# A change to a kernel

A Trainium2 kernel in Tile. Each change is traced through the code before it is run; then its result is given, and at the end why.

## The inputs

From the reference program:

~~~python
kernel_name = 'mk_perceiver_d4_seqx_r4_c9b012'
~~~

The reference program's inputs, by name, type and shape:

~~~text
x: float32 [32, 32, 256]
ctx_768: float32 [32, 257, 192]
L0_xattn_Wq: float32 [256, 256]
L0_xattn_bq: float32 [256]
L0_xattn_Wk: float32 [192, 256]
L0_xattn_bk: float32 [256]
L0_xattn_Wv: float32 [192, 256]
L0_xattn_bv: float32 [256]
L0_xattn_Wo: float32 [256, 256]
L0_xattn_bo: float32 [256]
L0_attn_Wq: float32 [256, 256]
L0_attn_Wk: float32 [256, 256]
L0_attn_Wv: float32 [256, 256]
L0_attn_Wo: float32 [256, 256]
L0_attn_Wqp: float32 [256, 256]
L0_attn_Wkp: float32 [256, 256]
L0_attn_lambda_raw: float32 [16]
L0_ffn_gate_w: float32 [256, 8]
L0_ffn_gate_b: float32 [8]
L0_ffn_w1: float32 [8, 256, 1024]
L0_ffn_b1: float32 [8, 1024]
L0_ffn_w2: float32 [8, 1024, 256]
L0_ffn_b2: float32 [8, 256]
L1_xattn_Wq: float32 [256, 256]
L1_xattn_bq: float32 [256]
L1_xattn_Wk: float32 [192, 256]
L1_xattn_bk: float32 [256]
L1_xattn_Wv: float32 [192, 256]
L1_xattn_bv: float32 [256]
L1_xattn_Wo: float32 [256, 256]
L1_xattn_bo: float32 [256]
L1_attn_w_qkv: float32 [256, 768]
L1_attn_w_out: float32 [256, 256]
L1_attn_b_out: float32 [256]
L1_attn_gamma: float32 [256]
L1_attn_beta: float32 [256]
L1_ffn_gate: float32 [256, 16]
L1_ffn_W1: float32 [16, 256, 512]
L1_ffn_b1: float32 [16, 512]
L1_ffn_W2: float32 [16, 512, 256]
L1_ffn_b2: float32 [16, 256]
L2_xattn_Wq: float32 [256, 512]
L2_xattn_Wk: float32 [192, 512]
L2_xattn_Wv: float32 [192, 512]
L2_xattn_Wo: float32 [512, 256]
L2_xattn_bo: float32 [256]
L2_attn_attention_mask: int32 [4, 512]
L2_attn_ln_attn_g: float32 [256]
L2_attn_ln_attn_b: float32 [256]
L2_attn_Wq: float32 [256, 256]
L2_attn_bq: float32 [256]
L2_attn_Wk: float32 [256, 256]
L2_attn_bk: float32 [256]
L2_attn_Wv: float32 [256, 256]
L2_attn_bv: float32 [256]
L2_attn_ln_conv_g: float32 [256]
L2_attn_ln_conv_b: float32 [256]
L2_attn_conv_w: float32 [256, 64, 4]
L2_attn_conv_b: float32 [256]
L2_attn_ln_boom_g: float32 [256]
L2_attn_ln_boom_b: float32 [256]
L2_attn_Wb: float32 [1024, 256]
L2_attn_bb: float32 [1024]
L2_attn_Wu: float32 [256, 1024]
L2_attn_bu: float32 [256]
L2_ffn_Wr: float32 [256, 8]
L2_ffn_br: float32 [8]
L2_ffn_W1: float32 [8, 256, 256]
L2_ffn_b1: float32 [8, 256]
L2_ffn_W2: float32 [8, 256, 256]
L2_ffn_b2: float32 [8, 256]
L3_xattn_Wq: float32 [256, 256]
L3_xattn_bq: float32 [256]
L3_xattn_Wk: float32 [192, 256]
L3_xattn_bk: float32 [256]
L3_xattn_Wv: float32 [192, 256]
L3_xattn_bv: float32 [256]
L3_attn_Wq: float32 [256, 16, 16]
L3_attn_Wk: float32 [256, 16, 16]
L3_attn_Wv: float32 [256, 16, 16]
L3_attn_Wout: float32 [16, 16, 256]
L3_ffn_qw: float32 [256, 256]
L3_ffn_qb: float32 [256]
L3_ffn_kw: float32 [256, 64]
L3_ffn_kb: float32 [64]
L3_ffn_vw: float32 [256, 64]
L3_ffn_vb: float32 [64]
L3_ffn_ow: float32 [256, 256]
L3_ffn_ob: float32 [256]
L3_ffn_gate_w: float32 [256, 8]
L3_ffn_w1: float32 [8, 256, 512]
L3_ffn_w2: float32 [8, 512, 256]
L3_ffn_norm1_w: float32 [256]
L3_ffn_norm2_w: float32 [256]
~~~

## The kernel

This version passes the check below. Parts that the changes do not touch are left out, as marked.

~~~python
from contextlib import ExitStack
import concourse.bass as bass
import concourse.tile as tile
from concourse import mybir
from concourse.masks import make_identity
from concourse._compat import with_exitstack
F32 = mybir.dt.float32
U32 = mybir.dt.uint32
I32 = mybir.dt.int32
AF = mybir.ActivationFunctionType
ALU = mybir.AluOpType
AX = mybir.AxisListType
PSUM = bass.MemoryType.PSUM
P = 128
B, S, D = 32, 32, 256
NT = B * S // P
NH = 2
HT = NT // NH
DC = 192
LK = 257
# ... lines 21 to 32 left out
def _offsets(sizes):
    at, out = 0, {}
# ... lines 35 to 40 left out
class Kernel:
# ... lines 42 to 49 left out
        self.small = pool("small", bufs=4)
# ... lines 51 to 53 left out
        self.xg = self.t(dram, [MOST_ROWS, D], "xg")
        self.yg = self.t(dram, [MOST_ROWS, D], "yg")
    def t(self, pool, shape, tag, bufs=None):
        self.n += 1
        kw = {} if bufs is None else {"bufs": bufs}
        return pool.tile(list(shape), F32, tag=tag, name=f"{tag}_{self.n}", **kw)
    def tu(self, pool, shape, tag, bufs=None):
        self.n += 1
        return pool.tile(list(shape), U32, tag=tag, name=f"{tag}_{self.n}", bufs=bufs)
    def mm_ps(self):
        return self.t(self.ps_m, [P, 512], "mm")
    def sc_ps(self):
        return self.t(self.ps_s, [P, 2, 512], "sc")
    def tp_ps(self):
        return self.mm_ps()
    def mm(self, out, lhsT, rhs, start=True, stop=True):
        self.nc.tensor.matmul(out, lhsT, rhs, start=start, stop=stop)
    def copy(self, out, in_):
        self.flip ^= 1
        if self.flip:
            self.nc.vector.tensor_copy(out, in_)
        else:
            self.nc.scalar.copy(out, in_)
    def col(self, name, i):
        s = COL_AT[name].start + i
        return self.cols[:, s : s + 1]
    def cst(self, name):
        return self.consts[:, CONST_AT[name]]
# ... lines 82 to 99 left out
    def rsqrt(self, var, n, eps, scale=1.0):
# ... lines 101 to 106 left out
        for _ in range(3):
# ... lines 108 to 113 left out
        self.ident = self.t(self.const, [P, P], "ident")
        make_identity(nc, self.ident)
        self.ones = self.t(self.const, [P, P], "ones")
# ... lines 117 to 126 left out
        self.parity = self.t(self.const, [P, 2], "parity")
# ... lines 128 to 132 left out
        one = self.t(self.small, [P, S], "one32", 1)
# ... lines 134 to 138 left out
    def clear_places(self):
        z = self.t(self.act, [P, D], "h", 4)
        self.nc.gpsimd.memset(z, 0.0)
        for i in range(MOST_ROWS // (8 * P)):
            self.nc.sync.dma_start(self.xg[i * 8 * P : (i + 1) * 8 * P, :].rearrange("(p j) d -> p j d", j=8), z.unsqueeze(1).to_broadcast([P, 8, D]))
    def load_ctx(self):
        nc, a = self.nc, self.a
        self.ctxA = self.t(self.const, [P, B * LK], "ctxA")
        self.ctxB = self.t(self.const, [P, B // 2 * LK], "ctxB")
        self.lastA = self.t(self.const, [P, B], "lastA")
        self.lastB = self.t(self.const, [P, B // 2], "lastB")
        self.lastZ = self.t(self.const, [P, B], "lastZ")
        nc.gpsimd.memset(self.lastZ, 0.0)
        self.lastB64 = self.t(self.const, [64, B], "lastB64")
        n = 4 * LK
        for g in range(8):
            s = slice(g * n, (g + 1) * n)
            nc.scalar.dma_start(self.ctxA[:, s], a["ctxT"][0:P, s])
            rest = a["ctxT"][P:DC, s].rearrange("p (i o k) -> p o i k", o=2, k=LK)
            for odd in range(2):
                nc.scalar.dma_start(
                    self.ctxB[64 * odd : 64 * odd + 64, g * 2 * LK : (g + 1) * 2 * LK].rearrange("p (i k) -> p i k", k=LK), rest[:, odd]
                )
            for ctx, last, m in ((self.ctxA, self.lastA, 4), (self.ctxB, self.lastB, 2)):
                v = ctx.rearrange("p (b k) -> p b k", k=LK)[:, g * m : (g + 1) * m, :]
                by = last[:, g * m : (g + 1) * m]
                nc.vector.tensor_copy(by.unsqueeze(2), v[:, :, LK - 1 : LK])
                nc.vector.tensor_tensor(v, v, by.unsqueeze(2).to_broadcast([P, m, LK]), ALU.subtract)
            for odd in range(2):
                r = slice(64 * odd, 64 * odd + 64)
                nc.vector.tensor_copy(
                    self.lastZ[r, 4 * g : 4 * g + 4].rearrange("p (i o) -> p o i", o=2)[:, odd], self.lastB[r, 2 * g : 2 * g + 2]
                )
        for odd in range(2):
            nc.sync.dma_start(self.lastB64.rearrange("p (i o) -> p o i", o=2)[:, odd], self.lastB[64 * odd : 64 * odd + 64, :])
    def of_last(self, out, w, b0, b1, bias):
        for f in range(2):
            fs = slice(f * P, (f + 1) * P)
            ps = self.mm_ps()
            self.mm(ps[:, 0 : b1 - b0], w[:, 0, fs], self.lastA[:, b0:b1], True, False)
            self.mm(ps[:, 0 : b1 - b0], w[:, 1, fs], self.lastZ[:, b0:b1], False, True)
            self.nc.scalar.activation(out[:, f, b0:b1], ps[:, 0 : b1 - b0], AF.Identity, bias=self.col(bias, f))
    def transpose_tile(self, src, dst, c0, gb=None):
        nc = self.nc
        tp = self.tp_ps()
        for c in range(2):
            nc.tensor.transpose(tp[:, c * P : (c + 1) * P], src[:, c * P : (c + 1) * P], self.ident)
        if gb is None:
            self.copy(dst[:, :, c0 : c0 + P], tp[:, 0:256].rearrange("p (c t) -> p c t", c=2))
        else:
            for c in range(2):
                nc.vector.tensor_scalar(
                    dst[:, c, c0 : c0 + P], tp[:, c * P : (c + 1) * P], self.col(gb[0], c), self.col(gb[1], c), ALU.mult, ALU.add
                )
    def norm(self, src, dst=None):
        nc = self.nc
        mv = self.t(self.small, [P, HT, 2], "mv")
        for i in range(HT):
            st = self.t(self.small, [P, 6], "st")
            nc.vector.bn_stats(st, src[i])
            nc.vector.bn_aggr(mv[:, i, :], st)
        rstd = self.rsqrt(mv[:, :, 1], HT, EPS)
        out = []
        for i in range(HT):
            h = dst[i] if dst else self.t(self.act, [P, D], "h", 4)
            nc.vector.tensor_scalar(h, src[i], mv[:, i, 0:1], rstd[:, i : i + 1], ALU.subtract, ALU.mult)
            out.append(h)
        return out
    def norm_T(self, src, dst=None, gb=None):
        halves = []
        for hf in range(NH):
            hT = self.t(self.act, [P, 2, 512], "hT", 3)
            s = slice(hf * HT, (hf + 1) * HT)
            for i, h in enumerate(self.norm(src[s], dst[s] if dst else None)):
                self.transpose_tile(h, hT, i * P, gb)
            halves.append(hT)
        return halves
    def project_T(self, dst, hT, w, nc_out, bias=None, func=AF.Identity):
        for f in range(nc_out):
            ps = self.mm_ps()
            for c in range(2):
                self.mm(ps, w[:, c, f * P : (f + 1) * P], hT[:, c, :], c == 0, c == 1)
            if bias is None and func is AF.Identity:
                self.copy(dst[:, f, :], ps)
            elif bias is None:
                self.nc.scalar.activation(dst[:, f, :], ps, func)
            else:
                self.nc.scalar.activation(dst[:, f, :], ps, func, bias=self.col(bias, f))
    def project_out(self, aT, w, n_in):
        ps = self.mm_ps()
        for c in range(n_in):
            self.mm(ps[:, 0:D], aT(c), w[:, c, :], c == 0, c == n_in - 1)
        return ps[:, 0:D]
    def add_row(self, row):
        for i in range(NT):
            self.nc.gpsimd.tensor_tensor(self.x[i], self.x[i], row, ALU.add)
    def softmax_row(self, src, p, g, scale, mx, sm):
        self.nc.scalar.activation(p[:, g, :], src, AF.Exp, bias=mx[:, g : g + 1], scale=scale, accum_out=sm[:, g : g + 1])
    def xattn_heads(self, L, clip=None):
        nc, a, tc = self.nc, self.a, self.tc
        scale = 0.25
        pre = f"L{L}_xattn_"
        wq = self.load_w(a[pre + "Wq"])
        wk, wv = self.load_wc(a[pre + "Wk"]), self.load_wc(a[pre + "Wv"])
# ... lines 243 to 376 stand in the diff
        vmean = self.t(pool, [P, 2, B], "vmean", 1)
# ... lines 378 to 385 stand in the diff
                meanA = self.t(pool, [P, B], "meanA", 1)
                nc.vector.tensor_reduce(meanA, self.ctxA.rearrange("p (b k) -> p b k", k=LK), AX.X, ALU.add)
                meanB = self.t(pool, [P, B // 2], "meanB", 1)
                nc.vector.tensor_reduce(meanB, self.ctxB.rearrange("p (b k) -> p b k", k=LK), AX.X, ALU.add)
                for f in range(2):
                    fs = slice(f * P, (f + 1) * P)
                    ps = self.sc_ps()
                    for odd in range(2):
                        r = slice(odd * 64, odd * 64 + 64)
# ... lines 395 to 403 stand in the diff
                self.mm(ps[:, 0:1], self.ones, row)
                nc.vector.tensor_scalar(bad, ps[:, 0:1], float(B * 16 * S * LK) - 0.5, None, ALU.is_lt)
            for f in range(2):
                nc.vector.copy_predicated(
                    aT[:, f, :].rearrange("p (b q) -> p b q", q=S),
                    bad.bitcast(U32).unsqueeze(2).to_broadcast([P, 16, S]),
                    vmean[:, f, hf * 16 : hf * 16 + 16].unsqueeze(2).to_broadcast([P, 16, S]),
                )
        return {"clip": clip, "end": end}
    def turned(self, pool, wk, nf, tag):
        w = self.t(pool, [P, nf, DC], tag, 1)
        for f in range(nf):
            fs = slice(f * P, (f + 1) * P)
            tp = self.tp_ps()
            self.nc.tensor.transpose(tp[:, 0:P], wk[:, 0, fs], self.ident)
            self.nc.tensor.transpose(tp[:, P:DC], wk[0:64, 1, fs], self.ident[0:64, 0:64])
            self.copy(w[:, f, :], tp[:, 0:DC])
        return w
    def keys_rows(self, pool, i, bufs=2):
        nc = self.nc
        rows = self.t(pool, [P, 2, 2, DC], "rows", bufs)
        tp = self.tp_ps()
        for o in range(2):
            for j in range(2):
                k0 = (2 * i + o) * LK + j * P
                nc.tensor.transpose(tp[:, (2 * o + j) * P : (2 * o + j + 1) * P], self.ctxA[:, k0 : k0 + P], self.ident)
        self.copy(rows[:, :, :, 0:P], tp.rearrange("p (o j d) -> p o j d", o=2, j=2))
        tp = self.tp_ps()
        for j in range(2):
            k0 = i * LK + j * P
            nc.tensor.transpose(tp[:, j * P : (j + 1) * P], self.ctxB[:, k0 : k0 + P], self.ident)
        self.copy(rows[:, :, :, P:DC], tp[:, 0:256].rearrange("p (j o d) -> p o j d", j=2, o=2))
        return rows
    def shifted(self, out, in_, by):
        self.flip ^= 1
        if self.flip:
            self.nc.vector.tensor_scalar(out, in_, by, None, ALU.add)
        else:
            self.nc.scalar.activation(out, in_, AF.Identity, bias=by)
    def xattn_turned(self):
        nc, a, tc = self.nc, self.a, self.tc
        pre = "L2_xattn_"
        scale = 64 ** -0.5
        NQ, BQ, TQ = 4, 8, 256
        bo = self.load_row(pre + "bo")
        with ExitStack() as st:
            pool = self.big = st.enter_context(tc.tile_pool(name="xa2", bufs=2))
            wq = self.load_w(a[pre + "Wq"], "e1", 2)
            wk = self.load_wc(a[pre + "Wk"], "e1", 2)
            wv = self.load_wc(a[pre + "Wv"], "e2", 2)
            wo = self.load_w(a[pre + "Wo"], "e2", 2)
            wkT = self.turned(pool, wk, 4, "wkT")
            hT = self.norm_T(self.x)
            self.add_row(bo)
            def queries(n):
                q = self.t(pool, [P, 4, TQ], "q", 1)
                ts = slice(n % 2 * TQ, n % 2 * TQ + TQ)
                for f in range(4):
                    if f % 2 == 0:
                        ps = self.mm_ps()
                    for c in range(2):
                        self.mm(ps[:, f % 2 * TQ : f % 2 * TQ + TQ], wq[:, c, f * P : (f + 1) * P], hT[n // 2][:, c, ts], c == 0, c == 1)
                    if f % 2 == 1:
                        self.copy(q[:, f - 1 : f + 1, :], ps.rearrange("p (f t) -> p f t", f=2))
                uA = self.t(pool, [P, BQ, 8, S], "uA", 2)
                uB = self.t(pool, [P, BQ // 2, 8, S], "uB", 2)
                for f in range(4):
                    ps = self.sc_ps()
                    heads = [slice(64 * e, 64 * e + 64) for e in range(2)]
                    for e, es in enumerate(heads):
                        self.mm(ps[:, e, 0:TQ], wkT[es, f, 0:P], q[es, f, :])
                    for o in range(2):
                        for e, es in enumerate(heads):
                            qs = q[es, f, :].rearrange("p (i o s) -> p o i s", o=2, s=S)[:, o]
                            self.mm(ps[64 * o : 64 * o + 64, e, TQ : TQ + P], wkT[es, f, P:DC], qs)
                    hs = slice(2 * f, 2 * f + 2)
                    self.copy(uA[:, :, hs, :].rearrange("p b e s -> p e b s"), ps[:, :, 0:TQ].rearrange("p e (b s) -> p e b s", s=S))
                    self.copy(uB[:, :, hs, :].rearrange("p b e s -> p e b s"), ps[:, :, TQ : TQ + P].rearrange("p e (b s) -> p e b s", s=S))
                return uA, uB
            def front(n, i, uA, uB):
                b0 = n * BQ + 2 * i
                scs = [self.sc_ps(), self.sc_ps()]
                for g in range(2):
                    gs = slice(4 * g, 4 * g + 4)
                    for o, sc in enumerate(scs):
                        self.mm(sc[:, g, 0:LK], uA[:, 2 * i + o, gs, :], self.ctxA[:, (b0 + o) * LK : (b0 + o + 1) * LK], True, False)
                    for o, sc in enumerate(scs):
                        r = slice(64 * o, 64 * o + 64)
                        self.mm(sc[:, g, 0:LK], uB[r, i, gs, :], self.ctxB[r, b0 // 2 * LK : (b0 // 2 + 1) * LK], False, True)
                out = []
                for sc in scs:
                    p = self.t(pool, [P, 2, LK], "p", 4)
                    mx = self.t(self.small, [P, 2], "mx")
                    sm = self.t(self.small, [P, 2], "sm")
                    nc.vector.reduce_max(mx, sc[:, :, 0:LK], axis=AX.X)
                    nc.vector.tensor_scalar(mx, mx, -scale, None, ALU.mult)
                    for g in range(2):
                        self.softmax_row(sc[:, g, 0:LK], p, g, scale, mx, sm)
                    nc.vector.reciprocal(sm, sm)
                    for g in range(2):
                        nc.vector.tensor_scalar(p[:, g, 0:256], p[:, g, 0:256], sm[:, g : g + 1], None, ALU.mult)
                    out.append(p)
                return out
            def back(n, i, uA, uB, ps_):
                b0 = n * BQ + 2 * i
                rows = self.keys_rows(pool, b0 // 2)
                pTs = []
                for p in ps_:
                    tp = self.tp_ps()
# ... lines 513 to 515 left out
                    pT = self.t(pool, [P, 2, 256], "pT", 2)
# ... lines 517 to 526 left out
                flat = lambda v: v.rearrange("p h s -> p (h s)")
# ... lines 528 to 530 left out
            def values(n, uA, uB):
                ps = self.sc_ps()
                for f in range(4):
                    for o in range(2):
                        r = slice(64 * o, 64 * o + 64)
                        for e in range(2):
                            h = 2 * f + e
                            out = ps[64 * e : 64 * e + 64, o, f * P : (f + 1) * P]
                            self.mm(out, wv[:, 0, h * 64 : h * 64 + 64], uA.rearrange("p (i o) h s -> p o i h s", o=2)[:, o, :, h, :], True, False)
                    for o in range(2):
                        r = slice(64 * o, 64 * o + 64)
                        for e in range(2):
                            h = 2 * f + e
                            out = ps[64 * e : 64 * e + 64, o, f * P : (f + 1) * P]
                            self.mm(out, wv[r, 1, h * 64 : h * 64 + 64], uB[r, :, h, :], False, True)
                oT = self.t(pool, [P, 4, TQ], "oT", 1)
                for o in range(2):
                    self.copy(
                        oT.rearrange("p f (i o s) -> p o f i s", o=2, s=S)[:, o], ps[:, o, :].rearrange("p (f i s) -> p f i s", f=4, s=S)
                    )
                for t in range(2):
                    self.onto_x(2 * n + t, self.project_out(lambda c: oT[:, c, t * P : (t + 1) * P], wo, 4))
            before = None
            for n in range(NQ):
                u = queries(n)
                for i in range(BQ // 2):
# ... lines 557 to 561 left out
                    before = (n, i, *u, p)
            back(*before)
            values(NQ - 1, *before[2:4])
    def xattn_one(self):
        nc, a, tc = self.nc, self.a, self.tc
        pre = "L3_xattn_"
        wq, wk, wv = self.load_w(a[pre + "Wq"]), self.load_wc(a[pre + "Wk"]), self.load_wc(a[pre + "Wv"])
        bv = self.load_row(pre + "bv")
        scale = D ** -0.5
        every = lambda v, o: v.rearrange("p (i o) -> p o i", o=2)[:, o]
        with ExitStack() as st:
            pool = st.enter_context(tc.tile_pool(name="xa3", bufs=2))
            wkT = self.turned(pool, wk, 2, "wkT")
            kb = self.t(pool, [P, 2, B], "kb", 1)
            for f in range(2):
                fs = slice(f * P, (f + 1) * P)
# ... lines 578 to 612 left out
            last = self.t(pool, [P, NT], "last", 1)
            nc.vector.tensor_copy(last, lastS[:, 0:NT])
            def front(i):
                sc = self.sc_ps()
                for k in range(2):
                    for b4 in range(4):
                        b = 4 * i + b4
                        u, ctx, c = ((uA, self.ctxA, b), (uB, self.ctxB, b // 2))[k]
                        self.mm(sc[b4 * S : b4 * S + S, 0, 0:LK], u[:, b * S : b * S + S], ctx[:, c * LK : (c + 1) * LK], k == 0, k == 1)
                rows = [self.keys_rows(pool, 2 * i + k, 4) for k in range(2)]
                p = self.t(pool, [P, 1, LK], "p", 2)
                mx = self.t(self.small, [P, 2], "mx")
                sm = self.t(self.small, [P, 2], "sm")
                s = last[:, i : i + 1]
                nc.vector.reduce_max(mx[:, 0:1], sc[:, 0, 0:LK], axis=AX.X)
                nc.vector.tensor_scalar(mx[:, 0:1], mx[:, 0:1], s, -scale, ALU.add, ALU.mult)
                nc.vector.scalar_tensor_tensor(mx[:, 0:1], s, scale, mx[:, 0:1], ALU.mult, ALU.add)
                self.softmax_row(sc[:, 0, 0:LK], p, 0, scale, mx, sm)
                nc.vector.reciprocal(sm[:, 0:1], sm[:, 0:1])
                return p, sm, rows
            def back(i, p, sm, rows):
                tp = self.tp_ps()
                for j in range(2):
                    nc.tensor.transpose(tp[:, j * P : (j + 1) * P], p[:, 0, j * P : (j + 1) * P], self.ident)
                pT = self.t(pool, [P, 2, P], "pT", 2)
# ... lines 638 to 645 left out
                tp = self.tp_ps()
# ... lines 647 to 660 left out
            before = None
            for i in range(NT):
# ... lines 663 to 665 left out
                before = got
            back(NT - 1, *before)
    def parted(self, dst, f, ps, bias=None, bias1=None):
        nc = self.nc
        src = ps.rearrange("p (b s) -> p b s", s=S)
        if bias is None:
            nc.vector.tensor_scalar(dst[:, f, :, 0, :], src, self.parity[:, 0:1], None, ALU.mult)
            nc.scalar.activation(dst[:, f, :, 1, :], src, AF.Copy, scale=self.parity[:, 1:2])
        else:
            nc.vector.tensor_scalar(dst[:, f, :, 0, :], src, bias, self.parity[:, 0:1], ALU.add, ALU.mult)
            nc.scalar.activation(dst[:, f, :, 1, :], src, AF.Identity, bias=bias1, scale=self.parity[:, 1:2])
    def attention(self, pool, wv, bv, wo, soften, causal, end):
        nc = self.nc
        quarter = [slice(32 * r, 32 * r + 32) for r in range(4)]
        def front(hf, i, parts, hT):
            ts = slice(i * P, (i + 1) * P)
            scs = [self.sc_ps(), self.sc_ps()]
# ... lines 683 to 704 left out
            pT = self.t(pool, [P, 512], "spT", 2)
            nc.vector.transpose(pT, p.rearrange("p h k -> p (h k)"))
            return hf * HT + i, v, pT
        def back(t, v, pT):
            scs = [self.sc_ps(), self.sc_ps()]
            for f in range(2):
                for r, rs in enumerate(quarter):
                    for b, bs in enumerate(quarter):
                        at = (2 * r + f) * 64
                        out = scs[b // 2][rs, b % 2, 0:P].rearrange("p (e f s) -> p f e s", e=2, f=2)[:, f]
                        self.mm(out, v[bs, f * P + 32 * r : f * P + 32 * r + 32], pT[bs, at : at + 64])
            oT = self.t(pool, [P, 2, P], "soT", 2)
            odd = self.parity[:, 1:2].bitcast(U32).unsqueeze(2).unsqueeze(3).to_broadcast([P, 2, 2, S])
            for k, sc in enumerate(scs):
                src = sc[:, :, 0:P].rearrange("p b (e f s) -> p e b f s", e=2, f=2)
                dst = oT.rearrange("p f (b s) -> p b f s", s=S)[:, 2 * k : 2 * k + 2]
                nc.scalar.copy(dst, src[:, 0])
                nc.vector.copy_predicated(dst, odd, src[:, 1])
            end(t, self.project_out(lambda c: oT[:, c, :], wo, 2))
        before = []
# ... lines 725 to 759 left out
    def l0_attn(self):
        nc, a, tc = self.nc, self.a, self.tc
        w = {n: self.load_w(a["L0_attn_" + n]) for n in ("Wq", "Wqp", "Wk", "Wkp", "Wv", "Wo")}
        hT = self.norm_T(self.x)
# ... lines 764 to 768 left out
        with ExitStack() as st:
            pool = st.enter_context(tc.tile_pool(name="sa0", bufs=1))
            W = [P, 2, 2, 512]
            def phases(hf):
                t = self.t(pool, W, "t", 1)
                th = self.t(pool, W, "th", 1)
                kt, kc, ks = (self.t(pool, [P, 2, 16, 2, S], n, 1) for n in ("kt", "kc", "ks"))
                qc, qs = (self.t(pool, [P, 2, 512], n, 1) for n in ("qc", "qs"))
                for n, (wt, wp) in enumerate((("Wq", "Wqp"), ("Wk", "Wkp"))):
                    for f in range(2):
                        fs = slice(f * P, (f + 1) * P)
# ... lines 780 to 875 left out
    def gates(self, hT, w, E, row=None):
        nc = self.nc
        lg = self.t(self.small, [P, NT, E], "lg", 1)
        for hf in range(NH):
# ... lines 880 to 892 left out
        W = [P, NT, E, E]
        other = lg.unsqueeze(2).to_broadcast(W)
        own = lg.unsqueeze(3).to_broadcast(W)
# ... lines 896 to 902 left out
        before = self.t(self.small, [P, NT, E], "top_n", 1)
        nc.vector.reduce_sum(before, gt, axis=AX.X)
        m = self.t(self.small, [P, NT, E], "top_m", 1)
        nc.vector.tensor_scalar(m, before, k - 0.5, None, ALU.is_lt)
        self.before = before
# ... lines 908 to 910 left out
        W = [P, NT, E]
        r = self.t(self.small, [P, NT], "wo_r", 1)
        nc.vector.reduce_max(r, lg, axis=AX.X)
# ... lines 914 to 921 left out
        nc.vector.reduce_sum(r, e, axis=AX.X)
# ... lines 923 to 927 left out
    def moe(self, pool, hT, E, H, w1, w2, b1, func, comb, acc, b2=None):
# ... lines 929 to 948 left out
        before = None
# ... lines 950 to 967 left out
        W = [P, NT, E]
        flat = lambda v: v.rearrange("p t e -> p (t e)")
        ps = self.mm_ps()
# ... lines 971 to 973 left out
        sums = self.t(self.small, [P, NT + 1, E], "sums", 1)
# ... lines 975 to 980 left out
    def places(self, pool, rank, comb, E, K, cap):
        nc = self.nc
        W, WK = [P, NT, E], [P, NT, K, E]
        seq = self.seq
        eid = seq[:, 0:E].unsqueeze(1).to_broadcast(W)
        held = self.t(pool, W, "pl_held", 1)
        nc.vector.tensor_scalar(held, rank, cap - 1.0, None, ALU.min)
        at = self.t(pool, W, "pl_at", 1)
# ... lines 989 to 999 left out
        for name, src in (("to", full), ("of", at), ("by", kept)):
# ... lines 1001 to 1010 left out
    def moe_rows(self, pool, h, E, H, K, cap, w1, w2, b1, func, m, comb, acc, b2=None):
# ... lines 1012 to 1014 left out
        to, of, by = self.places(pool, rank, comb, E, K, cap)
        rows = E * cap
# ... lines 1017 to 1058 left out
        before = None
# ... lines 1060 to 1108 left out
        nc.vector.reduce_max(top, total, axis=AX.X)
        flag = self.tu(self.small, [P, 1], "flag", 1)
        nc.vector.tensor_scalar(flag, top, cap + 0.5, None, ALU.is_gt)
        more = nc.values_load(flag[0:1, 0:1], min_val=0, max_val=1, skip_runtime_bounds_check_because="a comparison's result")
# ... lines 1113 to 1162 left out
        pre = "L2_attn_"
        wq, wk, wv = (self.load_w(a[pre + n]) for n in ("Wq", "Wk", "Wv"))
        rows = {n: self.load_row(pre + n) for n in ("conv_b", "bq", "bk", "bv", "bu")}
# ... lines 1166 to 1246 left out
        pre = "L3_ffn_"
        vb, ob, n1, n2 = (self.load_row(pre + n) for n in ("vb", "ob", "norm1_w", "norm2_w"))
# ... lines 1249 to 1294 left out
    k.xattn_heads(1, clip=1e4)
# ... lines 1296 to 1309 left out
    same = p[:, None] // S == p[None, :] // S
# ... lines 1311 to 1357 left out
~~~

## The check

Each version is built for the chip and then run in the instruction-level simulator with its race detector on. The run must end, and the outputs must be finite and agree with the reference within bounds. A version can fail by a data race, a semaphore race, a deadlock, NaN or inf, wrong values, a read of memory that it has not written, or a refusal by the build. The simulator fills memory that was never written with NaN and refuses most reads of bytes that still belong to an earlier tile. Tile gives a tile its slot at its first write; tiles of one tag take their slots in the order in which the code first writes them, while other ready work may be reordered; a deadlock over slots is found when the kernel is built. The race detector takes semaphore waits and drains, with what follows from them, as order. Queue order serves between TensorE's matmuls and transposes, except in the row-tile case below; on another engine it does not order a compute instruction's write after an earlier compute instruction's read, whatever the distance. It also counts as data races, when nothing orders them, two engines on one PSUM bank and 32-partition quadrant, reads included; two matmuls from different row tiles of one tiling mode into one bank and quadrant; and two Pool instructions in which different Q7 cores both read or both write the same 16 partitions, the cores being counted from each operand's start partition. A wait on an engine's compute instruction covers its earlier compute instructions. Most reads of SBUF or PSUM bytes last written under another tensor's name are refused, padding included.

## Change 1, to the kernel above

~~~diff
--- before.py
+++ after.py
@@ -243,134 +243,273 @@
         wo = self.load_w(a[pre + "Wo"])
         bo = self.load_row(pre + "bo")
         with ExitStack() as st:
-            pool = st.enter_context(tc.tile_pool(name=f"xa{L}", bufs=2))
+            outer = st.enter_context(tc.tile_pool(name=f"xo{L}", bufs=2))
             hT = self.norm_T(self.x)
             self.add_row(bo)
-            bq = self.t(pool, [P, 2, 2], "bq", 1)
+            aT = [self.t(outer, [P, 2, 512], "aT", 2) for _ in range(NH)]
+            bq = self.t(outer, [P, 2, 2], "bq", 1)
             at = COL_AT[pre + "bq"]
             nc.vector.tensor_tensor(
                 bq, self.cols[:, at].unsqueeze(2).to_broadcast([P, 2, 2]), self.parity.unsqueeze(1).to_broadcast([P, 2, 2]), ALU.mult
             )
-            qx, aT = [], []
-            for hf in range(NH):
-                q = self.t(pool, [P, 2, 16, 2, S], "qx", 2)
-                for f in range(2):
-                    ps = self.mm_ps()
-                    for c in range(2):
-                        self.mm(ps, wq[:, c, f * P : (f + 1) * P], hT[hf][:, c, :], c == 0, c == 1)
-                    self.parted(q, f, ps, self.col(pre + "bq", f), bq[:, f, 1:2])
-                qx.append(q)
-                aT.append(self.t(pool, [P, 2, 512], "aT", 2))
-            kb = self.t(pool, [P, 2, B], "kb", 1)
+            kb = self.t(outer, [P, 2, B], "kb", 1)
+            vb = self.t(outer, [P, 2, B], "vb", 1)
             self.of_last(kb, wk, 0, 8, pre + "bk")
-            vb = self.t(pool, [P, 2, B], "vb", 1)
-            guard = self.nan_guard(vb, wv, pool) if clip else None
-            def keys_values(i):
-                bs = (2 * i, 2 * i + 1)
-                rows = (slice(0, 64), slice(64, P))
-                kts = [self.t(pool, [P, 2, LK], "kt", 4) for _ in bs]
-                vs = [self.t(pool, [P, 2, D], "v", 4) for _ in bs]
-                for f in range(2):
-                    fs = slice(f * P, (f + 1) * P)
-                    pss = [self.mm_ps() for _ in bs]
-                    for b, ps in zip(bs, pss):
-                        self.mm(ps[:, 0:LK], wk[:, 0, fs], self.ctxA[:, b * LK : (b + 1) * LK], True, False)
-                    for r, ps in zip(rows, pss):
-                        self.mm(ps[:, 0:LK], wk[r, 1, fs], self.ctxB[r, i * LK : (i + 1) * LK], False, True)
-                    for b, ps, kt in zip(bs, pss, kts):
-                        nc.scalar.activation(kt[:, f, :], ps[:, 0:LK], AF.Identity, bias=kb[:, f, b : b + 1])
-                pss = [self.mm_ps() for _ in bs]
-                for j in range(2):
-                    for b, ps in zip(bs, pss):
-                        k0 = b * LK + j * P
-                        self.mm(ps[:, j * D : (j + 1) * D], self.ctxA[:, k0 : k0 + P], wv[:, 0, :], True, False)
-                    for r, ps in zip(rows, pss):
-                        k0 = i * LK + j * P
-                        self.mm(ps[:, j * D : (j + 1) * D], self.ctxB[r, k0 : k0 + P], wv[r, 1, :], False, True)
-                for ps, v in zip(pss, vs):
-                    self.copy(v, ps.rearrange("p (j d) -> p j d", j=2))
-                return kts, vs
-            def front(b, kt):
-                q = qx[b // 16]
-                out = []
-                scs = [self.sc_ps(), self.sc_ps()]
-                for f in range(2):
-                    for r in range(4):
-                        rs = slice(32 * r, 32 * r + 32)
-                        self.mm(scs[r // 2][64 * f : 64 * f + 64, r % 2, 0:LK], q[rs, f, b % 16, :, :], kt[rs, f, :])
-                for k, sc in enumerate(scs):
-                    p = self.t(pool, [P, 2, LK], "p", 4)
-                    mx = self.t(self.small, [P, 2], "mx")
-                    sm = self.t(self.small, [P, 2], "sm")
-                    src = sc[:, :, 0:LK]
-                    if clip:
-                        src = guard["clip"](2 * b + k, src, p, clip / scale, mx)
-                    else:
-                        nc.vector.reduce_max(mx, src, axis=AX.X)
-                    nc.vector.tensor_scalar(mx, mx, -scale, None, ALU.mult)
-                    for g in range(2):
-                        self.softmax_row(src[:, g, :], p, g, scale, mx, sm)
-                    nc.vector.reciprocal(sm, sm)
-                    nc.vector.tensor_scalar(p[:, 0, 0:256], p[:, 0, 0:256], sm[:, 0:1], None, ALU.mult)
-                    nc.gpsimd.tensor_tensor(p[:, 1, 0:256], p[:, 1, 0:256], sm[:, 1:2].to_broadcast([P, 256]), ALU.mult)
-                    out.append(p)
-                return out
-            def back(b, ps_, v, o):
-                pT = self.t(pool, [P, 2, 4, P], "pT", 2)
-                for j in range(2):
-                    tp = self.tp_ps()
-                    for r in range(4):
-                        nc.tensor.transpose(tp[:, r * P : (r + 1) * P], ps_[r // 2][:, r % 2, j * P : (j + 1) * P], self.ident)
-                    self.copy(pT[:, j], tp.rearrange("p (r t) -> p r t", r=4))
-                for f in range(2):
-                    for j in range(2):
-                        for r in range(4):
-                            rs = slice(32 * r, 32 * r + 32)
-                            out = o[rs, (b % 2 * 2 + f) * 64 : (b % 2 * 2 + f + 1) * 64]
-                            self.mm(out, v[:, j, f * P + 32 * r : f * P + 32 * r + 32], pT[:, j, r, f * 64 : f * 64 + 64], j == 0, j == 1)
-            def own(i, o):
-                src = o[:, 0:256].rearrange("p (b f e s) -> p e f b s", b=2, f=2, e=2)
-                tmp = self.t(pool, [P, 2, 2, S], "own", 2)
-                dst = aT[i // 8].rearrange("p f (b s) -> p f b s", s=S)[:, :, i % 8 * 2 : i % 8 * 2 + 2, :]
-                for f in range(2):
-                    nc.vector.tensor_scalar(tmp[:, f], src[:, 0, f], self.parity[:, 0:1], None, ALU.mult)
-                    nc.vector.scalar_tensor_tensor(dst[:, f], src[:, 1, f], self.parity[:, 1:2], tmp[:, f], ALU.mult, ALU.add)
+            def queries(pool):
+                qx = []
+                for hf in range(NH):
+                    q = self.t(pool, [P, 2, 16, 2, S], "qx", 2)
+                    for f in range(2):
+                        ps = self.mm_ps()
+                        for c in range(2):
+                            self.mm(ps, wq[:, c, f * P : (f + 1) * P], hT[hf][:, c, :], c == 0, c == 1)
+                        self.parted(q, f, ps, self.col(pre + "bq", f), bq[:, f, 1:2])
+                    qx.append(q)
+                return qx
             def project(hf):
-                if hf == 0:
-                    self.of_last(vb, wv, 0, B, self.value_bias(L))
                 v = aT[hf].rearrange("p f (b s) -> p f b s", s=S)
                 for f in range(2):
                     nc.vector.tensor_tensor(
                         v[:, f], v[:, f], vb[:, f, hf * 16 : hf * 16 + 16].unsqueeze(2).to_broadcast([P, 16, S]), ALU.add
                     )
-                if guard:
-                    guard["end"](hf, aT[hf])
                 for i in range(HT):
                     self.onto_x(hf * HT + i, self.project_out(lambda c: aT[hf][:, c, i * P : (i + 1) * P], wo, 2))
-            before = None
-            for i in range(B // 2):
-                kts, vs = keys_values(i)
-                if i == 0:
-                    self.of_last(kb, wk, 8, B, pre + "bk")
-                for o2 in range(2):
-                    p = front(2 * i + o2, kts[o2])
-                    if before is not None:
-                        if before[0] % 2 == 0:
-                            o = self.mm_ps()
-                        back(*before, o)
-                        if before[0] % 2 == 1:
-                            own(i - 1, o)
-                            if i == B // 4 and not guard:
-                                project(0)
-                    before = (2 * i + o2, p, vs[o2])
-            back(*before, o)
-            own(B // 2 - 1, o)
-            if guard:
+            with tc.tile_pool(name=f"xa{L}", bufs=2) as pool:
+                qx = queries(pool)
+                W = [P, B // 2, 4, 2]
+                last, most, sums = (self.t(pool, W, n, 1) for n in ("last", "most", "sums"))
+                heads = self.t(pool, [P, 4], "heads", 1)
+                nc.vector.reduce_sum(heads, self.cst("hm16").rearrange("p (r e) -> p r e", e=2), axis=AX.X)
+                def last_scores(b0, b1):
+                    n = b1 - b0
+                    prod = self.t(pool, [P, 2, 16, 2, S], "prod", 1)
+                    for f in range(2):
+                        nc.gpsimd.tensor_tensor(
+                            prod[:, f, 0:n].rearrange("p b e s -> p b (e s)"),
+                            qx[b0 // 16][:, f, b0 % 16 : b0 % 16 + n].rearrange("p b e s -> p b (e s)"),
+                            kb[:, f, b0:b1].unsqueeze(2).to_broadcast([P, n, 2 * S]), ALU.mult,
+                        )
+                    ps = self.mm_ps()
+                    for b in range(n):
+                        for f in range(2):
+                            self.mm(ps[64 * f : 64 * f + 64, 4 * b : 4 * b + 4], prod[:, f, b, :, :], heads)
+                    nc.vector.tensor_scalar(
+                        last[:, b0 // 2 : b1 // 2].rearrange("p i r o -> p i o r"),
+                        ps[:, 0 : 4 * n].rearrange("p (i o r) -> p i o r", o=2, r=4), scale, None, ALU.mult,
+                    )
+                def keys(i):
+                    kt = self.t(pool, [P, 2, 2, 256], "kt", 2)
+                    pss = [self.mm_ps() for _ in range(2)]
+                    for f in range(2):
+                        fs, at = slice(f * P, (f + 1) * P), slice(f * 256, f * 256 + 256)
+                        for o, ps in enumerate(pss):
+                            k0 = (2 * i + o) * LK
+                            self.mm(ps[:, at], wk[:, 0, fs], self.ctxA[:, k0 : k0 + 256], True, False)
+                        for o, ps in enumerate(pss):
+                            r = slice(64 * o, 64 * o + 64)
+                            self.mm(ps[:, at], wk[r, 1, fs], self.ctxB[r, i * LK : i * LK + 256], False, True)
+                    for o, ps in enumerate(pss):
+                        nc.scalar.copy(kt[:, :, o], ps.rearrange("p (f k) -> p f k", f=2))
+                    return kt
+                def values(i):
+                    v = self.t(pool, [P, 2, 2, D], "v", 3)
+                    pss = [self.mm_ps() for _ in range(2)]
+                    for j in range(2):
+                        for o, ps in enumerate(pss):
+                            k0 = (2 * i + o) * LK + j * P
+                            self.mm(ps[:, j * D : (j + 1) * D], self.ctxA[:, k0 : k0 + P], wv[:, 0, :], True, False)
+                        for o, ps in enumerate(pss):
+                            r, k0 = slice(64 * o, 64 * o + 64), i * LK + j * P
+                            self.mm(ps[:, j * D : (j + 1) * D], self.ctxB[r, k0 : k0 + P], wv[r, 1, :], False, True)
+                    for o, ps in enumerate(pss):
+                        nc.vector.tensor_copy(v[:, o], ps.rearrange("p (j d) -> p j d", j=2))
+                    return v
+                def front(i, kt):
+                    scs = [self.sc_ps(), self.sc_ps()]
+                    for o in range(2):
+                        for f in range(2):
+                            for r in range(4):
+                                rs, b = slice(32 * r, 32 * r + 32), 2 * i + o
+                                self.mm(
+                                    scs[r // 2][64 * f : 64 * f + 64, r % 2, o * 256 : o * 256 + 256],
+                                    qx[b // 16][rs, f, b % 16, :, :], kt[rs, f, o, :],
+                                )
+                    out = []
+                    for k, sc in enumerate(scs):
+                        p = self.t(pool, [P, 2, 2, 256], "p", 4)
+                        less = self.t(self.small, [P, 2, 2], "less")
+                        src = sc.rearrange("p r (o k) -> p r o k", o=2)
+                        la, mx, sm = (v[:, i, 2 * k : 2 * k + 2, :] for v in (last, most, sums))
+                        nc.vector.reduce_max(mx, src, axis=AX.X)
+                        nc.vector.scalar_tensor_tensor(mx, mx, scale, la, ALU.mult, ALU.add)
+                        nc.vector.tensor_tensor(mx, mx, la, ALU.max)
+                        nc.vector.tensor_tensor(less, la, mx, ALU.subtract)
+                        for g in range(2):
+                            for o in range(2):
+                                nc.scalar.activation(
+                                    p[:, g, o, :], src[:, g, o, :], AF.Exp, bias=less[:, g, o : o + 1], scale=scale, accum_out=sm[:, g, o : o + 1]
+                                )
+                        nc.scalar.activation(less, less, AF.Exp)
+                        nc.vector.tensor_tensor(sm, sm, less, ALU.add)
+                        r = self.t(self.small, [P, 2, 2], "over")
+                        nc.vector.reciprocal(r, sm)
+                        for g, eng in enumerate((nc.vector, nc.gpsimd)):
+                            eng.tensor_tensor(p[:, g], p[:, g], r[:, g].unsqueeze(2).to_broadcast([P, 2, 256]), ALU.mult)
+                        out.append(p)
+                    return out
+                def back(i, o, ps_, v):
+                    pT = self.t(pool, [P, 2, 4, P], "pT", 2)
+                    for j in range(2):
+                        tp = self.tp_ps()
+                        for r in range(4):
+                            nc.tensor.transpose(tp[:, r * P : (r + 1) * P], ps_[r // 2][:, r % 2, o, j * P : (j + 1) * P], self.ident)
+                        self.copy(pT[:, j], tp.rearrange("p (r t) -> p r t", r=4))
+                    ps = self.mm_ps()
+                    for f in range(2):
+                        for j in range(2):
+                            for r in range(4):
+                                rs = slice(32 * r, 32 * r + 32)
+                                self.mm(
+                                    ps[rs, f * 64 : f * 64 + 64], v[:, o, j, f * P + 32 * r : f * P + 32 * r + 32],
+                                    pT[:, j, r, f * 64 : f * 64 + 64], j == 0, j == 1,
+                                )
+                    src = ps[:, 0:P].rearrange("p (f e s) -> p e f s", f=2, e=2)
+                    own = self.t(pool, [P, 2, S], "own", 2)
+                    b = 2 * i + o
+                    dst = aT[b // 16].rearrange("p f (b s) -> p f b s", s=S)[:, :, b % 16, :]
+                    nc.vector.tensor_scalar(own, src[:, 0], self.parity[:, 0:1], None, ALU.mult)
+                    nc.vector.scalar_tensor_tensor(dst, src[:, 1], self.parity[:, 1:2], own, ALU.mult, ALU.add)
+                last_scores(0, 8)
+                kt, v = keys(0), values(0)
+                before = None
+                for i in range(B // 2):
+                    p = front(i, kt)
+                    if i + 1 < B // 2:
+                        kt = keys(i + 1)
+                    if before:
+                        back(i - 1, 0, *before)
+                    before_v = v
+                    if i + 1 < B // 2:
+                        v = values(i + 1)
+                    if before:
+                        back(i - 1, 1, *before)
+                    before = (p, before_v)
+                    if i == 0:
+                        self.of_last(kb, wk, 8, B, pre + "bk")
+                        last_scores(8, 16)
+                        last_scores(16, B)
+                        self.of_last(vb, wv, 0, B, self.value_bias(L))
+                    if i == B // 4 and not clip:
+                        project(0)
+                for o in range(2):
+                    back(B // 2 - 1, o, *before)
+                if clip:
+                    good = self.t(self.small, [P, 4], "good", 1)
+                    junk = self.t(pool, [P, 128], "junk", 1)
+                    flat = lambda v: v.rearrange("p i r o -> p (i r o)")
+                    for n, (v, by, op) in enumerate(((most, clip, ALU.is_le), (most, 200.0 - clip, ALU.is_ge), (sums, 3e38, ALU.is_le))):
+                        nc.vector.tensor_scalar(junk, flat(v), by, 0.0, op, ALU.add, accum_out=good[:, n : n + 1])
+                    nc.vector.reduce_sum(good[:, 3:4], good[:, 0:3], axis=AX.X)
+                    ps = self.mm_ps()
+                    self.mm(ps[:, 0:1], self.ones, good[:, 3:4])
+                    flag = self.tu(self.small, [P, 1], "flag", 1)
+                    nc.vector.tensor_scalar(flag, ps[:, 0:1], 3.0 * P * 128 - 0.5, None, ALU.is_lt)
+            if clip:
+                again = nc.values_load(flag[0:1, 0:1], min_val=0, max_val=1, skip_runtime_bounds_check_because="a comparison's result")
+                with tc.If(again > 0), tc.tile_pool(name=f"xg{L}", bufs=2) as pool:
+                    self.xattn_guarded(pool, queries(pool), kb, wk, wv, aT, clip)
                 project(0)
             project(1)
+    def xattn_guarded(self, pool, qx, kb, wk, wv, aT, clip):
+        nc = self.nc
+        scale = 0.25
+        guard = self.nan_guard(wv, pool)
+        def keys_values(i):
+            bs = (2 * i, 2 * i + 1)
+            rows = (slice(0, 64), slice(64, P))
+            kts = [self.t(pool, [P, 2, LK], "kt", 4) for _ in bs]
+            vs = [self.t(pool, [P, 2, D], "v", 4) for _ in bs]
+            for f in range(2):
+                fs = slice(f * P, (f + 1) * P)
+                pss = [self.mm_ps() for _ in bs]
+                for b, ps in zip(bs, pss):
+                    self.mm(ps[:, 0:LK], wk[:, 0, fs], self.ctxA[:, b * LK : (b + 1) * LK], True, False)
+                for r, ps in zip(rows, pss):
+                    self.mm(ps[:, 0:LK], wk[r, 1, fs], self.ctxB[r, i * LK : (i + 1) * LK], False, True)
+                for b, ps, kt in zip(bs, pss, kts):
+                    nc.scalar.activation(kt[:, f, :], ps[:, 0:LK], AF.Identity, bias=kb[:, f, b : b + 1])
+            pss = [self.mm_ps() for _ in bs]
+            for j in range(2):
+                for b, ps in zip(bs, pss):
+                    k0 = b * LK + j * P
+                    self.mm(ps[:, j * D : (j + 1) * D], self.ctxA[:, k0 : k0 + P], wv[:, 0, :], True, False)
+                for r, ps in zip(rows, pss):
+                    k0 = i * LK + j * P
+                    self.mm(ps[:, j * D : (j + 1) * D], self.ctxB[r, k0 : k0 + P], wv[r, 1, :], False, True)
+            for ps, v in zip(pss, vs):
+                self.copy(v, ps.rearrange("p (j d) -> p j d", j=2))
+            return kts, vs
+        def front(b, kt):
+            q = qx[b // 16]
+            out = []
+            scs = [self.sc_ps(), self.sc_ps()]
+            for f in range(2):
+                for r in range(4):
+                    rs = slice(32 * r, 32 * r + 32)
+                    self.mm(scs[r // 2][64 * f : 64 * f + 64, r % 2, 0:LK], q[rs, f, b % 16, :, :], kt[rs, f, :])
+            for k, sc in enumerate(scs):
+                p = self.t(pool, [P, 2, LK], "p", 4)
+                mx = self.t(self.small, [P, 2], "mx")
+                sm = self.t(self.small, [P, 2], "sm")
+                src = sc[:, :, 0:LK]
+                src = guard["clip"](2 * b + k, src, p, clip / scale, mx)
+                nc.vector.tensor_scalar(mx, mx, -scale, None, ALU.mult)
+                for g in range(2):
+                    self.softmax_row(src[:, g, :], p, g, scale, mx, sm)
+                nc.vector.reciprocal(sm, sm)
+                nc.vector.tensor_scalar(p[:, 0, 0:256], p[:, 0, 0:256], sm[:, 0:1], None, ALU.mult)
+                nc.gpsimd.tensor_tensor(p[:, 1, 0:256], p[:, 1, 0:256], sm[:, 1:2].to_broadcast([P, 256]), ALU.mult)
+                out.append(p)
+            return out
+        def back(b, ps_, v, o):
+            pT = self.t(pool, [P, 2, 4, P], "pT", 2)
+            for j in range(2):
+                tp = self.tp_ps()
+                for r in range(4):
+                    nc.tensor.transpose(tp[:, r * P : (r + 1) * P], ps_[r // 2][:, r % 2, j * P : (j + 1) * P], self.ident)
+                self.copy(pT[:, j], tp.rearrange("p (r t) -> p r t", r=4))
+            for f in range(2):
+                for j in range(2):
+                    for r in range(4):
+                        rs = slice(32 * r, 32 * r + 32)
+                        out = o[rs, (b % 2 * 2 + f) * 64 : (b % 2 * 2 + f + 1) * 64]
+                        self.mm(out, v[:, j, f * P + 32 * r : f * P + 32 * r + 32], pT[:, j, r, f * 64 : f * 64 + 64], j == 0, j == 1)
+        def own(i, o):
+            src = o[:, 0:256].rearrange("p (b f e s) -> p e f b s", b=2, f=2, e=2)
+            tmp = self.t(pool, [P, 2, 2, S], "own", 2)
+            dst = aT[i // 8].rearrange("p f (b s) -> p f b s", s=S)[:, :, i % 8 * 2 : i % 8 * 2 + 2, :]
+            for f in range(2):
+                nc.vector.tensor_scalar(tmp[:, f], src[:, 0, f], self.parity[:, 0:1], None, ALU.mult)
+                nc.vector.scalar_tensor_tensor(dst[:, f], src[:, 1, f], self.parity[:, 1:2], tmp[:, f], ALU.mult, ALU.add)
+        before = None
+        for i in range(B // 2):
+            kts, vs = keys_values(i)
+            for o2 in range(2):
+                p = front(2 * i + o2, kts[o2])
+                if before is not None:
+                    if before[0] % 2 == 0:
+                        o = self.mm_ps()
+                    back(*before, o)
+                    if before[0] % 2 == 1:
+                        own(i - 1, o)
+                before = (2 * i + o2, p, vs[o2])
+        back(*before, o)
+        own(B // 2 - 1, o)
+        for hf in range(NH):
+            guard["end"](hf, aT[hf])
     def value_bias(self, L):
         return "L1_xattn_bv_" if L else "L0_xattn_bv"
-    def nan_guard(self, vb, wv, pool):
+    def nan_guard(self, wv, pool):
         nc = self.nc
         count = self.t(pool, [P, B * 2], "count", 1)
         bad = self.t(pool, [P, 1], "bad", 1)
@@ -378,8 +517,8 @@
         def clip(n, src, junk, most, mx):
             nc.vector.tensor_scalar(junk, src, float("inf"), 0.0, ALU.is_le, ALU.add, accum_out=count[:, n : n + 1])
             held = self.t(pool, [P, 2, LK], "held", 2)
-            for g in range(2):
-                nc.vector.tensor_scalar(held[:, g, :], src[:, g, :], most, -most, ALU.min, ALU.max, accum_out=mx[:, g : g + 1])
+            nc.vector.tensor_scalar(held, src, most, -most, ALU.min, ALU.max)
+            nc.vector.reduce_max(mx, held, axis=AX.X)
             return held
         def end(hf, aT):
             if hf == 0:
@@ -395,9 +534,7 @@
                         every = lambda v: v.rearrange("p (i o) -> p o i", o=2)[:, odd]
                         self.mm(ps[:, odd, 0:16], wv[:, 0, fs], every(meanA), True, False)
                         self.mm(ps[:, odd, 0:16], wv[r, 1, fs], meanB[r, :], False, True)
-                        nc.vector.scalar_tensor_tensor(
-                            every(vmean[:, f, :]), ps[:, odd, 0:16], 1.0 / LK, every(vb[:, f, :]), ALU.mult, ALU.add
-                        )
+                        nc.vector.tensor_scalar(every(vmean[:, f, :]), ps[:, odd, 0:16], 1.0 / LK, None, ALU.mult)
                 row = self.t(self.small, [P, 1], "row_n")
                 nc.vector.reduce_sum(row, count, axis=AX.X)
                 ps = self.mm_ps()
~~~

### Trace

1. The hunks.
- Hunk 1, `xattn_heads`: new pool `outer` holds aT, bq, kb, vb; an inner pool `xa{L}` holds qx, last, most, sums, heads, prod, kt [P,2,2,256] (2 slots), v [P,2,2,D] (3 slots), p (4), pT, own, junk. New `last_scores`, `keys`, `values`, `front`, `back`, a new loop order, new small tags less, over, good, flag, and a `tc.If` that calls `xattn_guarded` (the old body) in pool `xg{L}`. PSUM tags mm and sc.
- Same hunk, end: `nan_guard` loses its vb argument.
- Hunk 2: `clip` becomes one clamp plus `reduce_max`.
- Hunk 3: vmean no longer adds vb.

2. The last key. `load_ctx` subtracts column LK-1 from ctx, so the old kt equals wk·ctx + kb, and key 256 equals kb with value 0. A score is q·kt_new + q·kb. With la = scale·q·kb, mx = max(scale·max(src)+la, la), less = la − mx. The Exp computes exp(scale·src + less), and exp(less) is the term of key 256, added to sm. All exponents are at most 0. The algebra matches, provided `last` is right.

3. Layout of `last_scores`. In `front` the score rows are 64f + (e,s), the quadrant r is the contraction range, and column group r%2 of scs[r//2]. In `last_scores` lhsT `prod[:, f, b, :, :]` is [128, 64], the output is `ps[64f:64f+64, 4b:4b+4]`, the same rows. Column (i o r) = 4(2i+o)+r = 4b+r. For n=16 the columns end at 64. `last[:, i, 2k:2k+2, :]` is indexed (r,o), and src is "p r o k". These agree. Calls: (0,8) writes i 0..3, (8,16) uses b0%16=8 and writes i 4..7, (16,32) uses qx[1] and writes i 8..15. `front(0)` needs only the first call; the other two are traced at i==0, after `of_last(kb, wk, 8, B, ...)`. Each matmul is a single start/stop group and nothing accumulates, so cleared bits do no harm.

4. `heads`. It must be 1 where partition p lies in quadrant r. It is the sum of pairs of `cst("hm16")`; the definition of hm16 is left out. The shape needs 8 columns. Heads of 16 features give 8 per 128 partitions, and pairs of them give four groups of 32, which fits the shape [P,4]. The values cannot be confirmed from the printed lines.

5. Accumulation in `keys`. For f=0: start into pss[0][0:256], start into pss[1][0:256], then both accumulate. For f=1 the start clears the bank's bits after group f=0 has finished, and its data stays. The Trainium skill, "PSUM — Partial Sum Buffer", states that a first matmul clears bits and not data, and that different row tiles must not write one bank at once. The 64-row tiles r=0:64 and r=64:128 go to pss[0] and pss[1], different tiles, so each bank sees one 64-row tile only. `values` has the same structure with j in place of f. Each bank is evacuated by one engine: ScalarE for kt, VectorE for v.

6. Row tiles in `front`. Bank (scs[r//2], r%2) is fixed by r, which is also the row tile. o picks columns 0:256 or 256:512, and f picks quadrants 0-1 or 2-3. Every bank is written by one row tile, and all 512 columns on 128 partitions are written before `reduce_max`. VectorE and ScalarE both read sc; the Exp needs `less`, which follows the `reduce_max`, so the two reads are ordered.

7. `back`. All matmuls have K=128. For f=0, j=0 four starts go to four quadrants, j=1 accumulates; f=1 then starts on columns 64:128 after f=0 is complete. `ps[:, 0:P]` is fully written. dst is [P,2,S] at b%16, src[:, e] is (f,s): shapes agree. Each new VectorE operation reads one PSUM tensor at most.

8. Slots. p: `front(i)` writes two tiles; those of i−1 live until `back(i-1,1)`; `front(i+1)` reuses them afterwards. Four slots hold i−1 and i. v: at trip i, v(i−1), v(i), v(i+1) are live when `values(i+1)` precedes `back(i-1,1)`: three, and bufs is 3. Trip 1: back(0,·) gets before=(p0, v0), since `before_v = v` was taken before `values(1)`. Trip 15: no keys or values, back(14,·), then back(15,·) with v15. kt: kt(i+1) is written while kt(i) is read by `front(i)`: two. prod has one slot and is released after its matmuls. mm: `keys` holds two tiles at once, as `values` does; the ps_m slot count is left out, but `keys_values` needs two as well, and `back` no longer holds `o` across calls. less, over: two per `front`, four slots. No cycle appears.

9. `project(0)` without clip at i==8. aT[0] covers b 0..15, that is i 0..7; back(7,0) and back(7,1) are traced earlier in trip 8. vb was written at i==0. hT is read only by `queries`, so writing x is harmless.

10. GpSimd. The prod multiplies and the p[:,1] multiply start at partition 0 on all operands, SBUF only, so each core keeps its 16 partitions. f=0 and f=1 write disjoint bytes. Access patterns have at most three free dims; (e s) merges contiguously.

11. The flag. most and sums are fully written over 16 trips × 2 k: 16·4·2 = 128 columns, equal to junk. Three counts per partition give 3·128·128, matching `3.0 * P * 128 - 0.5`. `is_le` with `accum_out` writes good[:,0:3], then good[:,3:4]. With ordinary scores most lies within ±1e4 and sums are at most 257, so flag = 0. flag lives in `self.small`, outside the closing pool; the tag "flag" with one slot is also used in `rest` and is released after `values_load`.

12. The `If` body must build even if skipped. It reads hT, wq, bq, kb, wk, wv, ctxA/B, all allocated outside, and writes aT. hT keeps two of three slots; nothing in the body allocates hT. wo stays live as before until `project`, and wq until the `If` body. Inside, vmean without vb is copied before `project` adds vb, which is consistent. aT slots are taken at first write in `back`, before the `If`.

13. Space, per partition. Old pool with clip: qx 16 KiB, aT 8, kt about 8, v 8, p 8, pT 8, held 4, own 1: about 62 KiB. New inner: qx 16, prod 8, kt 8, v 12, p 16, pT 8, last/most/sums 1.5, junk and own 1: about 71, plus outer about 8.6: 79 KiB, 17 KiB more. The pool `sa0` holds t, th, kt, kc, ks at 8 KiB each plus qc, qs: 48 and more unseen. `xa2` holds wkT 3, q 4, uA 16, uB 8, p 8, rows 6, pT 4, oT 4, and 16 for the weights of tags e1 and e2: 69 KiB. Neither shows that 79 KiB fits; the constants and weights are left out, so the total cannot be formed. xg opens after xa closes and, together with outer, matches the old size.

14. Weighing. No race, unwritten read, slot cycle or index fault follows from the printed lines. Open points: the 17 KiB of SBUF growth, which would refuse the build first, and the unseen contents of hm16. The riskiest new access is the read of v(i−1) in `back(i-1,1)` after `values(i+1)`, closed by `"v", 3`. The forecast is a pass, with a space refusal as the main alternative.

Verdict before the run: it passes the check (chance of passing: 62 in 100).

### Result

The version passed the check. It also gave the right result on a Trainium2 chip.

## Why change 1 passed

A near version failed with a data race:

~~~text
PsumBankConflict: PSUM bank conflict (core 0): PE WRITE(mm_88_401) and the earlier PE WRITE(mm_88_401) both use PSUM bank 3, partitions 0-31, and nothing orders them: the earlier instruction is PE instruction #48 and engine PE is only synchronized with PE instructions through #26. PSUM collision: two Tensor Engine matmuls from different row tiles (stationary operands at SBUF partitions 64 and 0, tiling mode 64x128) write the same PSUM bank quadrant (partitions 0-127 and 0-127) without ordering. The PE array runs different row tiles of one tiling mode concurrently; on trn2 this is NRT error 1004 (PSUM_COLLISION) at 4 or more fp32 columns per matmul and silently wrong sums at 1-2 columns.
[cut]
~~~

From that version to this one (the hunks that bear on the fault; one other is left out):

~~~diff
--- before.py
+++ after.py
@@ -301,13 +301,14 @@
                     kt = self.t(pool, [P, 2, 2, 256], "kt", 2)
                     pss = [self.mm_ps() for _ in range(2)]
-                    ctx = self.ctxA[:, 2 * i * LK : (2 * i + 2) * LK].rearrange("p (o k) -> p o k", k=LK)[:, :, 0:256]
-                    for f, ps in enumerate(pss):
-                        self.mm(ps.rearrange("p (o k) -> p o k", o=2), wk[:, 0, f * P : (f + 1) * P], ctx, True, False)
-                    for n in range(2):
-                        for o in range(2):
-                            f, r = n ^ o, slice(64 * o, 64 * o + 64)
-                            self.mm(pss[f][:, o * 256 : o * 256 + 256], wk[r, 1, f * P : (f + 1) * P], self.ctxB[r, i * LK : i * LK + 256], False, n == 1)
-                    for f, ps in enumerate(pss):
-                        nc.scalar.copy(kt[:, f], ps.rearrange("p (o k) -> p o k", o=2))
+                    for f in range(2):
+                        fs, at = slice(f * P, (f + 1) * P), slice(f * 256, f * 256 + 256)
+                        for o, ps in enumerate(pss):
+                            k0 = (2 * i + o) * LK
+                            self.mm(ps[:, at], wk[:, 0, fs], self.ctxA[:, k0 : k0 + 256], True, False)
+                        for o, ps in enumerate(pss):
+                            r = slice(64 * o, 64 * o + 64)
+                            self.mm(ps[:, at], wk[r, 1, fs], self.ctxB[r, i * LK : i * LK + 256], False, True)
+                    for o, ps in enumerate(pss):
+                        nc.scalar.copy(kt[:, :, o], ps.rearrange("p (f k) -> p f k", f=2))
                     return kt
                 def values(i):
~~~

The weak place is `keys`. Its second group of matmuls uses 64-row stationary operands, `wk[r, 1, fs]` with `r = slice(64 * o, 64 * o + 64)`, so o=0 and o=1 are two row tiles of one 64x128 mode. The Trainium skill, "PSUM — Partial Sum Buffer", states that different row tiles must not write one bank at the same time and that software has to keep them apart. The message states the same rule.

The version holds because the PSUM tile is chosen by o. In `for o, ps in enumerate(pss)` row tile o writes only pss[o], and f picks the columns, `slice(f * 256, f * 256 + 256)`. Each of the two banks meets a single 64-row tile, where queue order is enough.

The near version chose the tile by f, with `f, r = n ^ o, ...` and `pss[f][:, o * 256 : o * 256 + 256]`. The issue order was pss[0] from rows 0, pss[1] from rows 64, pss[1] from rows 0, pss[0] from rows 64. Each bank thus took both row tiles, on disjoint columns, with no wait between them. The message names operands at partitions 64 and 0 on `mm_88_401`, bank 3; the tile is likely pss[0] or pss[1]. `values` and `keys_values` index by o or r the same way.

The trace in hindsight. Step 5 decided it: rows 0:64 and 64:128 go to pss[0] and pss[1], the very pairing the near version broke. Step 14 named the read of v(i−1) as the riskiest access; the near version points at `keys` instead.

Step 11's bound of 257 on `sums` holds: the 256 Exp terms and the exp of `less` are each at most 1. Its "within ±1e4" is loose: the lower test is `200.0 - clip`, which is -9800 for `clip=1e4`, and it uses `ALU.is_ge`, not `is_le`. Step 1 lists flag among the new small tags, although `rest` already uses that tag, as step 11 itself says. Neither slip touches the verdict.

Steps 4 (hm16), 8 (slots of `ps_m`), 12 (building the `If` body) and 13 (space total) rested on left-out lines. The pass settles that the pools fit and that no slot cycle exists. Whether the `If` body ran is not shown.

To carry over. When a change packs several matmul groups into one PSUM tile and some use stationary operands on part of the partitions, list for each bank the operands' start partitions: two row tiles of one tiling mode must not share a bank and quadrant with nothing ordering them, even on disjoint columns.
